# Dynamic convolution, softmax attention and a one-hot routed feed-forward block

A Trainium2 kernel in raw Bass, and a series of changes to it. Each change is traced through the code, then its result is given.

The kernel walks four images, each cut into `NQ = 4` query blocks of 1024 positions, and its bodies overlap the attention of one block with the finishing of the previous one and the preparation of a later image. PE fills three PSUM banks and the `scores` and `z_ps` tensors, ACT computes exponentials and part of the drains, DVE does the other drains, the normalisations and the tap products, Pool copies keys, and SP loads images and stores results. In every body PE, ACT and DVE walk the same slot list, and the per-bank semaphores `filled` and `drained` together with `high_ready` order each fill against its drains. Scores pass through `scores_ready`, `probs_ready` and `pv_done` with a ring of four `probs` slots. A `flag` computed from norm maxima selects a second path that subtracts row maxima before the exponential and, for the first image, repeats the first block's attention.

## The inputs

The reference program's inputs, by name, type and shape:

~~~text
x: float32 [4, 64, 64, 64]
L0_tok_conv1_w: float32 [16, 64]
L0_tok_conv1_b: float32 [16]
L0_tok_bn_gamma: float32 [16]
L0_tok_bn_beta: float32 [16]
L0_tok_bn_mean: float32 [16]
L0_tok_bn_var: float32 [16]
L0_tok_conv2_w: float32 [9, 16]
L0_tok_conv2_b: float32 [9]
L0_attn_Wq: float32 [64, 64]
L0_attn_bq: float32 [64]
L0_attn_Wk: float32 [64, 64]
L0_attn_bk: float32 [64]
L0_attn_Wv: float32 [64, 64]
L0_attn_bv: float32 [64]
L0_ffn_router_w: float32 [32, 64]
L0_ffn_router_b: float32 [32]
L0_ffn_W1: float32 [32, 64, 16]
L0_ffn_b1: float32 [32, 16]
L0_ffn_W2: float32 [32, 16, 64]
L0_ffn_b2: float32 [32, 64]
~~~

## The kernel

This version passes the check below. Parts that the changes do not touch are left out, as marked.

~~~python
import numpy as np
import concourse.bass as bass
from concourse import mybir
from contextlib import ExitStack
from typing import NamedTuple
F32 = mybir.dt.float32
F32R = mybir.dt.float32r
I32 = mybir.dt.int32
ALU = mybir.AluOpType
ACT = mybir.ActivationFunctionType
AX_X = mybir.AxisListType.X
ds = bass.ds
B, C, IMG, W = 4, 64, 64, 64
O, TAPS = 16, 9
D = W
HH = 2
TILES = IMG // HH
S = TILES * 128
QB = 1024
BT = QB // 128
NQ = S // QB
BLOCKS = B * NQ
E, H = 32, 16
FT = E * H // 128
RING = 4
SCALE = float(D) ** -0.5
EPS = 1e-5
BIG = 2.0 ** 100
RSQRT_SEED = float(0x5F3759DF)
SAFE_SCORE = 60.0
NORM_LIMIT = 2 * SAFE_SCORE ** 2 / (SCALE ** 2 * (D + 1))
ONCE = dict(w2c=TAPS * 128, wqm=128, wqb=128, wkm=128, wkb=128,
            w1m=E * H, w1b=E * H, mask=E * H, rm=E, rb=E, wvm=130, wvb=130)
KEPT = dict(ident=128, w1c=128, w2=FT * D, b2=D, desc=E, bn=5, b2c=TAPS, e0=128)
def columns(parts):
    at, out = 0, {}
    for name, n in parts.items():
        out[name] = (at, at + n)
        at += n
    return out, at
ONCE_AT, ONCE_N = columns(ONCE)
KEPT_AT, KEPT_N = columns(KEPT)
SLOTS = {
# ... lines 44 to 51 left out
    9: ["hid0", "hid1"],
    10: ["xt", "hid2"],
    11: ["hid3"],
    12: ["hid4", "hid5"],
    13: ["hid6", "hid7"],
    14: ["o2"],
    15: ["fin", "g0", "g1"],
    16: ["nm0", "nm1"],
}
PRE = ("c1", "tap", "xt", "g", "nm")
SPLIT = ("yt", "xt", "g")
NBANK = 3
def opening_slots():
    taps = [[f"tap{t}@{i}" for t in range(TAPS)] for i in range(NQ + 1)]
    def query_side(i):
        return [f"g0@{i}", f"g1@{i}"], [f"nm0@{i}", f"nm1@{i}"]
    g, nm = query_side(0)
    slots = {-1: ["c1@0", *taps[0], "c1@1", *taps[1][:2], "xt@0", taps[1][2], *g, taps[1][3], *nm]}
    for i in range(1, NQ + 1):
        g, nm = query_side(i - 1) if i > 1 else ([], [])
        s = (i - 1) * BT // 2
        slots[s] = taps[i][2:5] if i > 1 else taps[i][4:5]
        slots[s + 1] = g + taps[i][5:6]
        slots[s + 2] = taps[i][6:7] + nm + taps[i][7:8]
        slots[s + 3] = taps[i][8:] + ([f"c1@{i + 1}", *taps[i + 1][:2], f"xt@{i}"] if i < NQ else [])
    return slots
def base(name):
    return name.split("@")[0]
def other(name, stage):
    return stage + name[len(base(name)):]
class Body:
    def __init__(self, b, lo, hi, attend, post, pre, slots=SLOTS, before=None):
        self.b, self.lo, self.hi = b, lo, hi
        self.attend, self.post, self.pre = attend, post, pre
        self.slots = {g: [n for n in names if (pre if n.startswith(PRE) else post)]
                      for g, names in slots.items()}
        order = [n for g in sorted(self.slots) for n in self.slots[g]]
        self.bank, self.nth, self.high = {}, {}, {}
        self.per_bank, self.per_high = [0] * NBANK, 0
# ... lines 91 to 103 left out
    def fills_before(self, name, qb):
        k = self.bank[name]
        return (qb - self.lo) * self.per_bank[k] + (self.start[k] + self.nth[name])
    def highs_before(self, name, qb):
        return (qb - self.lo) * self.per_high + (self.start_high + self.high[name])
    def filled(self, name, qb):
        return self.fills_before(name, qb) + 1
    def highs(self, name, qb, part=0):
        return self.highs_before(name, qb) + (part + 1)
    def block(self, qb):
        return qb + NQ * self.b
    def posts(self, qb):
        return self.block(qb)
    def prepares(self, name, qb):
        if "@" in name:
            i = int(name.split("@")[1])
            return i // NQ, i % NQ, i + 1
        return self.b + 1, qb, self.block(qb) + (NQ + 1)
# ... lines 122 to 125 left out
def later(count):
    return not isinstance(count, int) or count > 0
def bodies():
    end = {0: [f"{name}@{NQ}" for name in ("xt", "g0", "g1", "nm0", "nm1")]}
    spec = [(0, 0, 1, True, False, True, opening_slots()), (0, 0, 1, False, False, True, end)]
    for b in range(B):
        spec.append((b, 1 if b == 0 else 0, NQ, True, True, b < B - 1))
    spec.append((B, 0, 1, False, True, False))
    out = []
    for s in spec:
        out.append(Body(*s, before=out[-1] if out else None))
    return out
def vit_block_kernel(nc, x, once, kept, out):
# ... lines 139 to 141 left out
    with ExitStack() as ctx:
        def sb(name, shape, dt=F32):
            return ctx.enter_context(nc.sbuf_tensor(name, shape, dt))
        def sem(name):
            return ctx.enter_context(nc.semaphore(name))
# ... lines 147 to 156 left out
        g_low = sb("g_low", [128, S], F32R)
        probs = sb("probs", [128, RING, QB])
        z_sb = sb("z_sb", [128, 512])
        h2 = sb("h2", [128, BT, D])
# ... lines 161 to 163 left out
        pick = sb("pick", [128, BT, E])
        onehot = sb("onehot", [128, BT, E])
        onehot_t = sb("onehot_t", [128, QB], F32R)
        hidden = sb("hidden", [128, FT, QB])
        o2_sb = sb("o2_sb", [128, 512])
        out_sb = sb("out_sb", [128, BT, D])
        centred = sb("centred", [128, BT, D])
        squares = sb("squares", [128, BT, D])
        stat = sb("stat", [128, 8, BT])
        g_square = sb("g_square", [128, 2, 512], F32R)
        ones = sb("ones", [128, 128], F32R)
        norm_max = sb("norm_max", [128, 2, 2 * NQ])
        flag = sb("flag", [128, 1], I32)
        g_tile = sb("g_tile", [128, 2, 128], F32R)
        max4 = sb("max4", [128, 2, 4])
        neg_max = sb("neg_max", [128, TILES])
        diag = sb("diag", [128, 2, 4, 128])
        w = sb("w", [128, KEPT_N])
        conv2_w = sb("conv2_w", [128, TAPS * 128], F32R)
        w1_high = sb("w1_high", [128, E * H], F32R)
        w1_low = sb("w1_low", [128, E * H], F32R)
        mask_w = sb("mask_w", [128, E * H], F32R)
        router_w = sb("router_w", [128, E, 2], F32R)
        wv_w = sb("wv_w", [128, 130])
        wqk = sb("wqk", [64, 2, 128])
# ... lines 189 to 198 left out
        scores = ctx.enter_context(nc.psum_tensor("scores", [128, 2, QB], F32))
        z_ps = ctx.enter_context(nc.psum_tensor("z_ps", [128, 512], F32))
        banks = [ctx.enter_context(nc.psum_tensor(f"bank{k}", [128, 512], F32)) for k in range(NBANK)]
        kept_loaded, once_loaded, once_rest_loaded = sem("kept_loaded"), sem("once_loaded"), sem("once_rest_loaded")
        x_first_loaded = sem("x_first_loaded")
        x_loaded = [sem("x_loaded0"), sem("x_loaded1")]
        qk_weights_ready, a_written, a_high_ready = sem("qk_weights_ready"), sem("a_written"), sem("a_high_ready")
        bn_ready, weights_ready = sem("bn_ready"), sem("weights_ready")
        constants_ready, pool_weights_ready = sem("constants_ready"), sem("pool_weights_ready")
        weights_high_ready = sem("weights_high_ready")
        filled = [sem(f"filled{k}") for k in range(NBANK)]
        drained = [sem(f"drained{k}") for k in range(NBANK)]
        high_ready = sem("high_ready")
        usual = Way(sem("scores_ready"), sem("probs_ready"), sem("pv_done"))
        again = Way(sem("scores_ready_again"), sem("probs_ready_again"), sem("pv_done_again"))
        z_copied = sem("z_copied")
        conv1_low_ready = sem("conv1_low_ready")
        xn_ready, keys_ready, last_keys_ready = sem("xn_ready"), sem("keys_ready"), sem("last_keys_ready")
        y_ready, onehot_ready = sem("y_ready"), sem("onehot_ready")
        out_ready, out_stored, out_sb_free = sem("out_ready"), sem("out_stored"), sem("out_sb_free")
        flag_ready = sem("flag_ready")
        g_tile_ready = sem("g_tile_ready")
        max_scores_ready, max_scores_read = sem("max_scores_ready"), sem("max_scores_read")
        diag_ready, shifted_ready = sem("diag_ready"), sem("shifted_ready")
        shifted_high_ready, shifted_split = sem("shifted_high_ready"), sem("shifted_split")
        block = ctx.enter_context(nc.Block())
        def by_parity(cols):
            return cols.rearrange("p (t a q) -> p t a q", a=2, q=128)
        def each_block(eng, body, run):
            if body.hi - body.lo == 1:
                run(body.lo)
            else:
                with eng.Fori(body.lo, body.hi) as qb:
                    run(qb)
        @block.sync
        def _(sp):
            def load_image(b, lo, hi, loaded):
                for half in range(HH):
                    r0, r1 = max(lo, 1 - half), min(hi, TILES + 2 - half)
                    i0 = half * TILES + r0 - 1
                    sp.dma_start(xin[half * C:(half + 1) * C, b % 2, r0:r1, :],
                                 x[b, :, i0:i0 + r1 - r0, :]).then_inc(loaded, 16)
            def store_block(body, qb):
                img = (qb + (NQ - 1)) // NQ + (body.b - 1)
                row = (qb + (NQ - 1)) % NQ
                sp.wait_ge(out_ready, body.posts(qb))
                for half in range(HH):
                    rows = out.rearrange("b (c h q t) w -> b q h c (t w)", c=C, h=HH, q=NQ)
                    sp.dma_start(rows[ds(img, 1), ds(row, 1), half, :, :].rearrange("b q c n -> (b q c) n"),
                                 out_sb[half * C:(half + 1) * C, :, :].rearrange("c t w -> c (t w)")
                                 ).then_inc(out_stored, 16)
                sp.wait_ge(out_stored, body.posts(qb) * 32)
                sp.sem_inc(out_sb_free, 1)
# ... lines 252 to 259 left out
            for body in rest:
                if 1 <= body.b and body.b + 1 < B:
                    sp.wait_ge(xn_ready, NQ * body.b)
                    load_image(body.b + 1, 0, TILES + 2, x_loaded[(body.b + 1) % 2])
                each_block(sp, body, lambda qb: store_block(body, qb))
# ... lines 265 to 267 left out
        def _(pool):
            P = nc.gpsimd
# ... lines 270 to 288 left out
            def copy_keys(body, name, turn):
                img, qb, count = body.prepares(name, turn)
                pool.wait_ge(xn_ready, count)
                nc.gpsimd.tensor_copy(keys[:, img % 2, ds(qb * BT, BT), :],
                                      xn_block[:, :, :]).then_inc(keys_ready, 1)
            def copy_last_keys(b):
                if b:
                    pool.wait_ge(usual.pv_done, NQ * TILES * b)
                nc.gpsimd.tensor_copy(last_keys[:, :, :], keys[:, b % 2, TILES - 2:, :]).then_inc(last_keys_ready, 1)
            for i in range(NQ):
                copy_keys(opening, f"xt@{i}", 0)
            pool.wait_ge(keys_ready, NQ)
            copy_last_keys(0)
            copy_keys(opening, f"xt@{NQ}", 0)
# ... lines 303 to 308 left out
        def _(pe):
            def fill(body, full, turn):
# ... lines 311 to 319 left out
                if name == "c1":
                    if full == "c1@0":
                        pe.wait_ge(x_first_loaded, 32)
                    else:
                        pe.wait_ge(x_loaded[par], 32 * (img // 2 + 1))
                    last = nc.tensor.matmul(bank[:, :], keep["w1c"], xin[:, par, ds(qb * BT + 1, BT), :],
                                            start=True, stop=True)
# ... lines 327 to 350 left out
                elif name.startswith("g"):
                    c = int(name[1:])
                    xt = other(full, "xt")
                    pe.wait_ge(drained[body.bank[xt]], body.filled(xt, turn))
                    cols = keys_t[:, par, ds(qb * QB + c * 512, 512)]
                    nc.tensor.matmul(bank[:, :], a_high[:, :], cols, start=True, stop=False)
# ... lines 357 to 381 left out
                elif name == "o2":
# ... lines 383 to 387 left out
                    for c in range(2):
                        last = nc.tensor.matmul(bank[64 * c:64 * c + 64, :], keep["b2"],
                                                onehot_t[:, c * 512:(c + 1) * 512].bitcast(F32),
                                                start=False, stop=True)
                else:
                    pe.wait_ge(drained[body.bank["o2"]], body.filled("o2", qb))
                    for j in range(4):
                        last = nc.tensor.transpose(bank[:, j * 128:(j + 1) * 128],
                                                   o2_sb[:, j * 128:(j + 1) * 128], ident)
                last.then_inc(filled[k], 1)
            def score(way, b, kt, qb, block):
                before = block * TILES + (kt - 1)
                if later(before):
                    pe.wait_ge(way.probs_ready, before)
                lhs = keys_t[:, b % 2, kt * 128:(kt + 1) * 128]
                for c in range(2):
                    cols = ds(qb * QB + c * 512, 512)
                    dst = scores[:, kt % 2, c * 512:(c + 1) * 512]
                    nc.tensor.matmul(dst, lhs, g_high[:, cols], start=True, stop=False)
                    last = nc.tensor.matmul(dst, lhs, g_low[:, cols], start=False, stop=True)
                last.then_inc(way.scores_ready, 1)
            def weigh(way, keys_of_tile, kt, block):
                if kt == 0 and later(block):
                    pe.wait_ge(z_copied, block)
                pe.wait_ge(way.probs_ready, block * TILES + (kt + 1))
                for c in range(2):
                    last = nc.tensor.matmul(z_ps[64 * c:64 * c + 64, :], keys_of_tile,
                                            probs[:, kt % RING, c * 512:(c + 1) * 512],
                                            start=(kt == 0), stop=(kt == TILES - 1))
                last.then_inc(way.pv_done, 1)
            def run(body, qb):
                par = body.b % 2
                for name in body.slots.get(-1, []):
                    fill(body, name, qb)
                if body is opening:
                    for name in ("g0@0", "g1@0"):
                        pe.wait_ge(drained[body.bank[name]], body.filled(name, qb))
                for g in range(TILES // 2):
                    if body.attend:
                        if body is opening and g * 2 % BT == 0:
                            name = f"xt@{g * 2 // BT}"
                            pe.wait_ge(drained[body.bank[name]], body.filled(name, qb))
                        score(usual, body.b, 2 * g, qb, body.block(qb))
                        score(usual, body.b, 2 * g + 1, qb, body.block(qb))
                    if g == 0 and body.post:
                        pe.wait_ge(last_keys_ready, (body.block(qb) + (NQ - 1)) // NQ)
                        for u in range(2):
                            weigh(usual, last_keys[:, u, :], TILES - 2 + u, body.block(qb) - 1)
                    for name in body.slots.get(g, []):
                        fill(body, name, qb)
                    if body.attend and g:
                        if body is opening and (2 * g - 2) % BT == 0:
                            pe.wait_ge(keys_ready, (2 * g - 2) // BT + 1)
                        for kt in (2 * g - 2, 2 * g - 1):
                            weigh(usual, keys[:, par, kt, :], kt, body.block(qb))
                for name in body.slots.get(TILES // 2, []):
                    fill(body, name, qb)
            def attend_again():
                for kt in range(TILES):
                    score(again, 0, kt, 0, 0)
                    if 0 < kt < TILES - 1:
                        weigh(again, keys[:, 0, kt - 1, :], kt - 1, 0)
                pe.wait_ge(again.probs_ready, TILES)
            def find_max(b, after):
                def tile(r):
                    for u in range(2):
                        pe.wait_ge(g_tile_ready, (r + 16 * b) * 2 + (u + 1))
                        for part in range(4):
                            before = (r + 16 * b) * 8 + (4 * u + part - 1)
                            if later(before):
                                pe.wait_ge(max_scores_read, before)
                            for c in range(2):
                                k0 = part * QB + c * 512
                                last = nc.tensor.matmul(scores[:, part % 2, c * 512:(c + 1) * 512],
                                                        g_tile[:, u, :], keys_t[:, b % 2, k0:k0 + 512],
                                                        start=True, stop=True)
                            last.then_inc(max_scores_ready, 1)
                def shift(r):
                    for u in range(2):
                        pe.wait_ge(diag_ready, (r + 4 * b) * 2 + (u + 1))
                        before = (r + 4 * b) * 2 + (u - 1)
                        if later(before):
                            pe.wait_ge(shifted_split, before)
                        cols = keys_t[:, b % 2, ds(r * QB + u * 512, 512)]
                        nc.tensor.matmul(banks[u][:, :], a_high[:, :], cols, start=True, stop=False)
                        nc.tensor.matmul(banks[u][:, :], a_low[:, :], cols, start=False, stop=False)
                        nc.tensor.matmul(banks[u][:, :], keep["e0"],
                                         diag[:, u, :, :].rearrange("p j n -> p (j n)"),
                                         start=False, stop=True).then_inc(shifted_ready, 1)
                for k in range(NBANK):
                    pe.wait_ge(drained[k], after.start[k])
                pe.wait_ge(usual.probs_ready, max(TILES * NQ * b, TILES))
                tile(0)
                with pe.Fori(1, TILES // 2) as r:
                    tile(r)
                shift(0)
                with pe.Fori(1, NQ) as r:
                    shift(r)
                pe.wait_ge(max_scores_read, 128 * (b + 1))
                pe.wait_ge(shifted_split, 8 * (b + 1))
            def shift_if_needed(b, after):
                pe.wait_ge(flag_ready, b + 1)
                with pe.If(pe.value_load(flag[0:1, 0:1], min_val=0, max_val=1)):
                    find_max(b, after)
                    if b == 0:
                        attend_again()
                with pe.Else():
                    pe.sem_inc(max_scores_ready, 4 * TILES)
                    pe.sem_inc(shifted_ready, S // 512)
            pe.wait_ge(qk_weights_ready, 1)
            nc.tensor.matmul(z_ps[:, 0:128], wqk[:, 0, :], wqk[:, 1, :], start=True, stop=True).then_inc(a_written, 1)
            pe.wait_ge(kept_loaded, 16)
            run(opening, 0)
            shift_if_needed(0, opening_end)
            run(opening_end, 0)
            for body, before in zip(rest, [opening_end, *rest]):
                if 0 < body.b < B:
                    for name in ("xt", "g0", "g1"):
                        pe.wait_ge(drained[before.bank[name]], before.filled(name, NQ - 1))
                    pe.wait_ge(keys_ready, NQ * (body.b + 1))
                    shift_if_needed(body.b, body)
                each_block(pe, body, lambda qb: run(body, qb))
            run(epilogue, 0)
        @block.scalar
        def _(act):
            def drain(body, full, turn):
                k = body.bank[full]
                bank = banks[k]
                name, qb = base(full), turn
                if name.startswith(PRE):
                    img, qb, prepared = body.prepares(full, turn)
                    par = img % 2
                if name == "c1":
                    act.wait_ge(filled[k], body.filled(full, turn))
                    nc.scalar.activation(conv1_split[:, :], bank[:, :], ACT.Relu, bias=bn[:, 1:2], scale=bn[:, 0:1])
                    nc.scalar.activation(conv1_full[64:128, :], bank[64:128, :], ACT.Relu, bias=bn[64:128, 1:2],
                                         scale=bn[64:128, 0:1]).then_inc(drained[k], 1)
                elif name.startswith(("yt", "xt")):
                    act.wait_ge(filled[k], body.filled(full, turn))
                    dst = by_parity(y_t[0:64, :] if name[0] == "y" else keys_t[0:64, par, ds(qb * QB, QB)])
                    for odd in range(2):
                        nc.scalar.copy(dst[:, :, odd, :], bank[64 * odd:64 * odd + 64, :].rearrange(
                            "p (t q) -> p t q", q=128)).then_inc(high_ready, 1)
                elif name.startswith("g"):
                    act.wait_ge(filled[k], body.filled(full, turn))
                    c = int(name[1:])
                    nc.scalar.activation(g_square[:, c, :], bank[:, :], ACT.Square)
                    nc.scalar.copy(g_high[:, ds(qb * QB + c * 512, 512)], bank[:, :]).then_inc(high_ready, 1)
                elif name.startswith("ot"):
                    act.wait_ge(filled[k], body.filled(full, turn))
                    c = int(name[2:])
                    nc.scalar.copy(onehot_t[0:E, c * 512:(c + 1) * 512], bank[0:E, :]).then_inc(drained[k], 1)
                elif name.startswith("hid"):
                    act.wait_ge(filled[k], body.filled(full, turn))
                    f, c = divmod(int(name[3:]), 2)
                    nc.scalar.activation(hidden[:, f, c * 512:(c + 1) * 512], bank[:, :],
                                         ACT.Relu).then_inc(drained[k], 1)
            def exponentiate(way, kt, block):
                n = block * TILES
                act.wait_ge(way.scores_ready, n + (kt + 1))
                if later(n + (kt + 1 - RING)):
                    act.wait_ge(way.pv_done, n + (kt + 1 - RING))
                nc.scalar.activation(probs[:, kt % RING, :], scores[:, kt % 2, :], ACT.Exp,
                                     scale=SCALE).then_inc(way.probs_ready, 1)
            def run(body, qb):
                for g in range(-1, TILES // 2 + 1):
                    if body.attend and 0 <= g < TILES // 2:
                        for kt in (2 * g, 2 * g + 1):
                            exponentiate(usual, kt, body.block(qb))
                    for name in body.slots.get(g, []):
                        drain(body, name, qb)
            def find_max(b):
                def tile(r, first_tile):
                    for u in range(2):
                        if not first_tile:
                            act.wait_ge(max_scores_ready, (r + 16 * b) * 8 + (4 * u - 4))
                        nc.scalar.copy(g_tile[:, u, :], g_high[:, ds((r * 2 + u) * 128, 128)]
                                       ).then_inc(g_tile_ready, 1)
                def shift(r):
                    for u in range(2):
                        act.wait_ge(shifted_ready, (r + 4 * b) * 2 + (u + 1))
                        nc.scalar.copy(g_high[:, ds(r * QB + u * 512, 512)], banks[u][:, :]
                                       ).then_inc(shifted_high_ready, 1)
                act.drain()
                tile(0, True)
                with act.Fori(1, TILES // 2) as r:
                    tile(r, False)
                with act.Fori(0, NQ) as r:
                    shift(r)
                act.drain()
            def shift_if_needed(b):
                act.wait_ge(flag_ready, b + 1)
                with act.If(act.value_load(flag[0:1, 0:1], min_val=0, max_val=1)):
                    find_max(b)
                    if b == 0:
                        act.wait_ge(usual.pv_done, TILES - 2)
                        for kt in range(TILES):
                            exponentiate(again, kt, 0)
                with act.Else():
                    act.sem_inc(g_tile_ready, TILES)
                    act.sem_inc(shifted_high_ready, S // 512)
            act.wait_ge(once_loaded, 16)
            nc.scalar.copy(conv2_w[:, :], load["w2c"]).then_inc(weights_high_ready, 1)
            act.wait_ge(a_written, 1)
            nc.scalar.copy(a_high[:, :], z_ps[:, 0:128]).then_inc(a_high_ready, 1)
            act.wait_ge(bn_ready, 1)
            run(opening, 0)
            shift_if_needed(0)
# ... lines 596 to 602 left out
        def _(dve):
            V = nc.vector
            def settle():
                dve.drain()
            def wide(v, n):
                return v.unsqueeze(v.ndim).broadcast_to([*v.shape, n])
            def rsqrt(dst, v, half):
                V.tensor_scalar(half.bitcast(I32), v.bitcast(I32), 1, None, ALU.logical_shift_right)
                settle()
                V.tensor_scalar(dst.bitcast(I32), half.bitcast(I32), -1.0, RSQRT_SEED, ALU.mult, ALU.add)
                settle()
                for _ in range(3):
                    V.scalar_tensor_tensor(half, dst, -0.5, dst, ALU.mult, ALU.mult)
                    settle()
                    V.tensor_tensor(half, half, v, ALU.mult)
                    settle()
                    V.scalar_tensor_tensor(dst, half, 1.5, dst, ALU.add, ALU.mult)
                    settle()
            total, var, scratch, rstd = (stat[:, k, :] for k in range(4))
            def normalise(src):
                V.reduce_sum(total, src, AX_X)
                settle()
                V.scalar_tensor_tensor(centred[:, :, :], wide(total, D), -1.0 / D, src, ALU.mult, ALU.add)
                settle()
                V.tensor_tensor(squares[:, :, :], centred[:, :, :], centred[:, :, :], ALU.mult)
                settle()
                V.reduce_sum(total, squares[:, :, :], AX_X)
                settle()
                V.tensor_scalar(var, total, 1.0 / D, EPS, ALU.mult, ALU.add)
                settle()
                rsqrt(rstd, var, scratch)
            def write_normalised(dst):
                return V.tensor_tensor(dst[:, :, 1:D], centred[:, :, 1:D], wide(rstd, D - 1), ALU.mult)
            def residual(body, qb):
                slot = qb + (NQ * (body.b % 2) + 2 * NQ - 1)
                return hres[:, ds(slot % (2 * NQ) * BT, BT), :]
            def layernorm(block, prepared):
                settle()
                normalise(block)
                if later(prepared - 1):
                    dve.wait_ge(keys_ready, prepared - 1)
                write_normalised(xn_block).then_inc(xn_ready, 1)
            def drain(body, full, turn):
# ... lines 646 to 657 left out
                elif name.startswith("tap"):
# ... lines 659 to 667 left out
                    elif t == 0:
                        dve.wait_ge(x_loaded[par], 32 * (img // 2 + 1))
                    dve.wait_ge(filled[k], body.filled(full, turn))
                    V.scalar_tensor_tensor(dst, flt, keep["b2c"][:, t:t + 1], pix, ALU.add,
                                           ALU.mult).then_inc(drained[k], 1)
                    settle()
                    if t:
                        V.tensor_tensor(mine[:, :, lo:hi], mine[:, :, lo:hi], dst, ALU.add)
                    if t == TAPS - 1 and (body is not opening or prepared == NQ + 1):
                        layernorm(mine, prepared)
                elif name.startswith(("yt", "xt")):
                    high, low = (by_parity(y_t[r, :] if name[0] == "y" else keys_t[r, par, ds(qb * QB, QB)])
                                 for r in (slice(0, 64), slice(64, 128)))
                    for odd in range(2):
                        dve.wait_ge(high_ready, body.highs(full, turn, odd))
                        last = V.tensor_tensor(low[:, :, odd, :], bank[64 * odd:64 * odd + 64, :].rearrange(
                            "p (t q) -> p t q", q=128), high[:, :, odd, :].bitcast(F32), ALU.subtract)
                    last.then_inc(drained[k], 1)
                elif name.startswith("g"):
                    cols = ds(qb * QB + int(name[1:]) * 512, 512)
                    dve.wait_ge(high_ready, body.highs(full, turn))
                    V.tensor_tensor(g_low[:, cols], bank[:, :], g_high[:, cols].bitcast(F32),
                                    ALU.subtract).then_inc(drained[k], 1)
                elif name.startswith("nm"):
                    dve.wait_ge(filled[k], body.filled(full, turn))
                    V.reduce_max(norm_max[:, par, ds(qb * 2 + int(name[2:]), 1)], bank[:, :],
                                 AX_X).then_inc(drained[k], 1)
                    if full == f"nm1@{NQ - 1}":
                        raise_flag(0)
                elif name.startswith("pz"):
                    n = int(name[2:])
                    dve.wait_ge(filled[k], body.filled(full, turn))
                    both = bank[:, 0:260].rearrange("p (j a w) -> p j a w", j=2, a=2)
                    rs = stat[:, 4, :].rearrange("p (a j) -> p j a", a=2)[:, 2 * n:2 * n + 2, :]
                    V.reciprocal(rs, both[:, :, :, D])
                    settle()
                    rows = h2[:, :, :].rearrange("p (a j) w -> p j a w", a=2)[:, 2 * n:2 * n + 2]
                    V.tensor_tensor(rows, both[:, :, :, 0:D], wide(rs, D), ALU.mult).then_inc(drained[k], 1)
                    if n:
                        settle()
                        V.tensor_tensor(h2[:, :, :], h2[:, :, :], residual(body, qb), ALU.add)
                        settle()
                        normalise(h2[:, :, :])
                        write_normalised(y_block).then_inc(y_ready, 1)
                elif name == "lg":
                    dve.wait_ge(filled[k], body.filled(full, turn))
                    V.reduce_sum(logits[:, :, :], bank[:, :].rearrange("p (t e s) -> p t e s", t=BT, s=2),
                                 AX_X).then_inc(drained[k], 1)
                    settle()
                    best = stat[:, 5, :]
                    V.reduce_max(best, logits[:, :, :], AX_X)
# ... lines 719 to 731 left out
                elif name == "fin":
# ... lines 733 to 735 left out
                    for a in range(2):
                        tiles = slice(4 * a, 4 * a + 4)
                        last = V.scalar_tensor_tensor(out_sb[:, tiles, :], both[:, :, a, :], 0.0, h2[:, tiles, :],
                                                      ALU.max, ALU.add)
                    last.then_inc(drained[k], 1)
                    settle()
                    V.engine_nop().then_inc(out_ready, 1)
            def run(body, qb):
                if body.post:
                    dve.wait_ge(usual.pv_done, body.posts(qb) * TILES)
                    V.tensor_copy(z_sb[:, :], z_ps[:, :]).then_inc(z_copied, 1)
                for g in range(-1, TILES // 2 + 1):
                    for name in body.slots.get(g, []):
                        drain(body, name, qb)
            def find_max(b):
                def tile(r):
                    for u in range(2):
                        for part in range(4):
                            dve.wait_ge(max_scores_ready, (r + 16 * b) * 8 + (4 * u + part + 1))
                            V.reduce_max(max4[:, u, part:part + 1], scores[:, part % 2, :],
                                         AX_X).then_inc(max_scores_read, 1)
                        settle()
                        V.tensor_reduce(neg_max[:, ds(r * 2 + u, 1)], max4[:, u, :], AX_X, ALU.max, negate=True)
                def shift(r):
                    for u in range(2):
                        if later((r + 4 * b) * 2 + (u - 1)):
                            dve.wait_ge(shifted_ready, (r + 4 * b) * 2 + (u - 1))
                        V.tensor_tensor(diag[:, u, :, :], ident.unsqueeze(1).broadcast_to([128, 4, 128]),
                                        wide(neg_max[:, ds((r * 2 + u) * 4, 4)], 128), ALU.mult
                                        ).then_inc(diag_ready, 1)
                    for u in range(2):
                        cols = ds(r * QB + u * 512, 512)
                        dve.wait_ge(shifted_high_ready, (r + 4 * b) * 2 + (u + 1))
                        V.tensor_tensor(g_low[:, cols], banks[u][:, :], g_high[:, cols].bitcast(F32),
                                        ALU.subtract).then_inc(shifted_split, 1)
                with dve.Fori(0, TILES // 2) as r:
                    tile(r)
                settle()
                shift(0)
                with dve.Fori(1, NQ) as r:
                    shift(r)
            def raise_flag(b):
                worst = stat[:, 6, 0:1]
                settle()
                V.reduce_max(worst, norm_max[:, b % 2, :], AX_X)
                settle()
                V.tensor_scalar(flag[:, :], worst, NORM_LIMIT, None, ALU.is_gt).then_inc(flag_ready, 1)
            def shift_if_needed(b):
                if b:
                    raise_flag(b)
                dve.wait_ge(flag_ready, b + 1)
                with dve.If(dve.value_load(flag[0:1, 0:1], min_val=0, max_val=1)):
                    find_max(b)
                with dve.Else():
                    dve.sem_inc(max_scores_read, 4 * TILES)
                    dve.sem_inc(diag_ready, S // 512)
                    dve.sem_inc(shifted_split, S // 512)
            for par in range(2):
                V.memset(xin[0:64, par, 0:1, :], 0.0)
                V.memset(xin[64:128, par, TILES + 1:TILES + 2, :], 0.0)
            dve.wait_ge(kept_loaded, 16)
            V.tensor_scalar(bn[:, 2:3], keep["bn"][:, 4:5], EPS, None, ALU.add)
            V.tensor_tensor(bn[:, 5:6], keep["bn"][:, 0:1], keep["bn"][:, 1:2], ALU.subtract)
            settle()
            rsqrt(bn[:, 3:4], bn[:, 2:3], bn[:, 4:5])
            V.tensor_tensor(bn[:, 0:1], bn[:, 3:4], keep["bn"][:, 2:3], ALU.mult)
            settle()
            V.scalar_tensor_tensor(bn[:, 1:2], bn[:, 5:6], bn[:, 0:1], keep["bn"][:, 3:4], ALU.mult,
                                   ALU.add).then_inc(bn_ready, 1)
            dve.wait_ge(once_loaded, 16)
            V.tensor_tensor(wqk[:, 0, :], load["wqm"][0:64], load["wqb"][0:64], ALU.subtract)
            V.tensor_tensor(wqk[:, 1, :], load["wkm"][0:64], load["wkb"][0:64],
# ... lines 808 to 812 left out
            dve.wait_ge(a_high_ready, 1)
            V.tensor_tensor(a_low[:, :], z_ps[:, 0:128], a_high[:, :].bitcast(F32), ALU.subtract)
            settle()
            V.engine_nop().then_inc(weights_ready, 1)
# ... lines 817 to 826 left out
def _pack(parts, at, n):
    buf = np.zeros((128, n), np.float32)
    for name, a in parts.items():
        lo, hi = at[name]
        buf[:a.shape[0], lo:hi] = a.reshape(a.shape[0], -1)
    return buf
def _less_row0(w, bias):
    main, base = np.array(w), np.zeros_like(w)
    main[0] = bias
    base[1:] = w[0:1]
    return main, base
def kernel(**inputs):
# ... lines 839 to 847 left out
    def twice(m, axis):
        return np.concatenate([m, m], axis)
    def value_diag(m, one):
        v = np.zeros((128, 130), np.float32)
        for k in range(2):
            v[64 * k:64 * k + 64, 65 * k:65 * k + 64] = m
            v[64 * k, 65 * k + 64] = one
        return v
# ... lines 856 to 872 left out
    kept = _pack(dict(ident=np.eye(128, dtype=np.float32), w1c=w1c.reshape(128, 128), w2=w2,
                      b2=a["L0_ffn_b2"], desc=np.tile(np.arange(E, 0, -1, dtype=np.float32), (128, 1)),
                      bn=np.tile(bn, (8, 1)), b2c=np.tile(a["L0_tok_conv2_b"][order], (128, 1)), e0=e0),
# ... lines 876 to 878 left out
    args = [nc.dram_tensor(n, v.shape, F32, kind="ExternalInput").ap() for n, v in arrays.items()]
    out = nc.dram_tensor("out_dram", (B, S, D), F32, kind="ExternalOutput").ap()
# ... lines 881 to 884 left out
~~~

## The check

Each version is built for the chip and then run in the instruction-level simulator with its race detector on. The run must end, and the outputs must be finite and agree with the reference within bounds. A version can fail by a data race (a PSUM bank conflict among them), a semaphore race, a deadlock, NaN or inf, wrong values, a read of memory that it has not written, or a refusal by the build. The simulator fills memory that was never written with NaN and refuses most reads of bytes that still belong to an earlier tile.

## Change 1, to the kernel above

~~~diff
--- before.py
+++ after.py
@@ -790,9 +790,6 @@
                     dve.sem_inc(max_scores_read, 4 * TILES)
                     dve.sem_inc(diag_ready, S // 512)
                     dve.sem_inc(shifted_split, S // 512)
-            for par in range(2):
-                V.memset(xin[0:64, par, 0:1, :], 0.0)
-                V.memset(xin[64:128, par, TILES + 1:TILES + 2, :], 0.0)
             dve.wait_ge(kept_loaded, 16)
             V.tensor_scalar(bn[:, 2:3], keep["bn"][:, 4:5], EPS, None, ALU.add)
             V.tensor_tensor(bn[:, 5:6], keep["bn"][:, 0:1], keep["bn"][:, 1:2], ALU.subtract)
~~~

The change deletes the DVE memsets that zero row 0 of `xin[0:64]` and row `TILES + 1` of `xin[64:128]` for both parities. Two things are to be checked: whether every row of `xin` that the `c1` fills and the `tap` drains read is written by `load_image` or another instruction first, and whether the image's top and bottom border rows still enter the convolution as zeros.

`load_image` takes `r0 = max(lo, 1 - half)` and `r1 = min(hi, TILES + 2 - half)`. With `TILES = 32`, half 0 gets rows 1 to 33 of `xin[0:64]` and half 1 gets rows 0 to 32 of `xin[64:128]`. Row 0 of the first half and row 33 of the second lie outside every load, and the deleted lines named exactly these two. A `c1` fill reads `ds(qb * BT + 1, BT)`, rows 1 to 32 over the four blocks, which the loads cover. A `tap` drain multiplies by `pix` over all `BT` rows, since `mine[:, :, lo:hi]` clips columns only. For block 0 the taps one row up cover rows 0 to 7, and for block 3 the taps one row down cover rows 26 to 33.

The zeros of the border came from the deleted memsets. In image 0's first block, drained by DVE in slot -1, an upward tap finds row 0 loaded on partitions 64 to 127 with image row 31, and never written on partitions 0 to 63. The simulator refuses such a read, and a chip would multiply whatever SBUF held.

Verdict: it reads memory that it has not written, or goes out of bounds.

Result: the version read memory that it had not written, or went out of bounds.

~~~text
RuntimeError: Attempt to read data for sbuf tensor xin (id: 6) accessed memory that's partially uninitialized
~~~

## Change 2, to the kernel above

~~~diff
--- before.py
+++ after.py
@@ -70,10 +70,10 @@
     for i in range(1, NQ + 1):
         g, nm = query_side(i - 1) if i > 1 else ([], [])
         s = (i - 1) * BT // 2
-        slots[s] = taps[i][2:5] if i > 1 else taps[i][4:5]
-        slots[s + 1] = g + taps[i][5:6]
-        slots[s + 2] = taps[i][6:7] + nm + taps[i][7:8]
-        slots[s + 3] = taps[i][8:] + ([f"c1@{i + 1}", *taps[i + 1][:2], f"xt@{i}"] if i < NQ else [])
+        slots[s + 0] = taps[i][2:6] if i > 1 else taps[i][4:6]
+        slots[s + 1] = taps[i][6:8] + g
+        slots[s + 2] = taps[i][8:] + ([f"c1@{i + 1}", *taps[i + 1][:2]] if i < NQ else [])
+        slots[s + 3] = nm + ([f"xt@{i}"] if i < NQ else [])
     return slots
 def base(name):
     return name.split("@")[0]
@@ -173,6 +173,7 @@
         g_square = sb("g_square", [128, 2, 512], F32R)
         ones = sb("ones", [128, 128], F32R)
         norm_max = sb("norm_max", [128, 2, 2 * NQ])
+        first_scale = sb("first_scale", [128, 1])
         flag = sb("flag", [128, 1], I32)
         g_tile = sb("g_tile", [128, 2, 128], F32R)
         max4 = sb("max4", [128, 2, 4])
@@ -216,7 +217,7 @@
         xn_ready, keys_ready, last_keys_ready = sem("xn_ready"), sem("keys_ready"), sem("last_keys_ready")
         y_ready, onehot_ready = sem("y_ready"), sem("onehot_ready")
         out_ready, out_stored, out_sb_free = sem("out_ready"), sem("out_stored"), sem("out_sb_free")
-        flag_ready = sem("flag_ready")
+        flag_ready, first_scale_ready = sem("flag_ready"), sem("first_scale_ready")
         g_tile_ready = sem("g_tile_ready")
         max_scores_ready, max_scores_read = sem("max_scores_ready"), sem("max_scores_read")
         diag_ready, shifted_ready = sem("diag_ready"), sem("shifted_ready")
@@ -542,7 +543,7 @@
                     f, c = divmod(int(name[3:]), 2)
                     nc.scalar.activation(hidden[:, f, c * 512:(c + 1) * 512], bank[:, :],
                                          ACT.Relu).then_inc(drained[k], 1)
-            def exponentiate(way, kt, block):
+            def exponentiate(way, kt, block, scale=SCALE):
                 n = block * TILES
                 act.wait_ge(way.scores_ready, n + (kt + 1))
                 if later(n + (kt + 1 - RING)):
~~~

The change regroups the `tap`, `g`, `nm`, `c1` and `xt` fills within `opening_slots` and declares `first_scale`, `first_scale_ready` and a `scale` parameter, all unused. Two things are to be checked: whether each `xt` and `c1` fill in the new order waits only on work that the engines reach without it, and whether each `nm` fill reads `g_square` before the next `g` drain overwrites it.

`Body` flattens `slots` in slot order, and PE, ACT and DVE all walk `body.slots.get(g, [])`, so one list orders fills and drains. With `s` = 0, 4, 8, slot `s + 2` holds `tap8@i`, `c1@{i+1}` and two taps of the next block, and slot `s + 3` holds `nm` (none for `s` = 0), then `xt@i`. A `c1` fill waits on `x_loaded[par]`, raised by SP. The nine taps of block i all precede `xt@i`, and its `layernorm` asks for `keys_ready` of i, which Pool gives after the earlier block's `xn_ready`. PE needs `xt@1`, `xt@2`, `xt@3` at groups 4, 8, 12, and they sit in slots 3, 7, 11. Taps, `c1` and `xt` consume no `g` or `nm` result, so moving those later starves nothing.

ACT overwrites `g_square[:, c, :]` only after `filled[k]` of the next `g`. The list gives `g@0`, `nm@0` in slot -1, then `g` in 5, 9, 13 and `nm` in 7, 11, 15. The Trainium skill, "TensorE: Matmul & The Clock Gate", states that matmuls complete in program order, so a finished `g` fill means the preceding `nm` fill has finished reading.

Verdict: it passes the check.

Result: the version passed the check.

## Change 3, on top of change 2

~~~diff
--- before.py
+++ after.py
@@ -549,12 +549,14 @@
                 if later(n + (kt + 1 - RING)):
                     act.wait_ge(way.pv_done, n + (kt + 1 - RING))
                 nc.scalar.activation(probs[:, kt % RING, :], scores[:, kt % 2, :], ACT.Exp,
-                                     scale=SCALE).then_inc(way.probs_ready, 1)
+                                     scale=scale).then_inc(way.probs_ready, 1)
             def run(body, qb):
                 for g in range(-1, TILES // 2 + 1):
                     if body.attend and 0 <= g < TILES // 2:
                         for kt in (2 * g, 2 * g + 1):
-                            exponentiate(usual, kt, body.block(qb))
+                            if body is opening and kt == 0:
+                                act.wait_ge(first_scale_ready, 1)
+                            exponentiate(usual, kt, body.block(qb), first_scale[:, 0:1] if body is opening else SCALE)
                     for name in body.slots.get(g, []):
                         drain(body, name, qb)
             def find_max(b):
@@ -695,6 +697,13 @@
                                  AX_X).then_inc(drained[k], 1)
                     if full == f"nm1@{NQ - 1}":
                         raise_flag(0)
+                    elif full == "nm1@0":
+                        worst = stat[:, 7, 0:1]
+                        settle()
+                        V.reduce_max(worst, norm_max[:, 0, 0:2], AX_X)
+                        settle()
+                        V.tensor_scalar(first_scale[:, :], worst, NORM_LIMIT, SCALE, ALU.is_le,
+                                        ALU.mult).then_inc(first_scale_ready, 1)
                 elif name.startswith("pz"):
                     n = int(name[2:])
                     dve.wait_ge(filled[k], body.filled(full, turn))
~~~

The change makes DVE compute `first_scale` after `nm1@0`, either `SCALE` or zero, and makes ACT wait for it and scale the opening block's exponentials by it. Two things are to be checked: whether DVE reaches the increment of `first_scale_ready` without needing anything ACT does after its wait, and whether a zero in `first_scale` always comes with a `flag` that makes `attend_again` recompute that block.

`nm1@0` is the last name in slot -1. ACT drains slot -1 at `g = -1` and reaches `act.wait_ge(first_scale_ready, 1)` only at `g = 0`. PE issues every slot -1 fill before its first `score`, and DVE's drains in that slot need those fills, ACT's slot -1 drains and SP's loads; block 0's `layernorm` skips its `keys_ready` wait. None of these lies behind the new wait, so the single increment meets the single wait. The `settle()` calls separate the `norm_max` write, `worst` and its use. `scale` may be a per-partition [128,1] operand, as the Trainium skill states in "ScalarE: Activation LUTs".

`first_scale` is `(worst <= NORM_LIMIT) * SCALE` with `worst` over `norm_max[:, 0, 0:2]`. `raise_flag(0)` tests `> NORM_LIMIT` over all eight columns, which include those two, so a maximum that gives zero also gives `flag` 1; the branch already takes partition 0 to speak for all. Beside PE's `attend_again`, ACT then runs `exponentiate(again, kt, 0)` with the default `SCALE` for all 32 tiles, and `weigh` of tile 0 has `start=True`, so the sum made with scale zero is replaced.

Verdict: it passes the check.

Result: the version passed the check.

## Change 4, on top of change 2

~~~diff
--- before.py
+++ after.py
@@ -549,12 +549,14 @@
                 if later(n + (kt + 1 - RING)):
                     act.wait_ge(way.pv_done, n + (kt + 1 - RING))
                 nc.scalar.activation(probs[:, kt % RING, :], scores[:, kt % 2, :], ACT.Exp,
-                                     scale=SCALE).then_inc(way.probs_ready, 1)
+                                     scale=scale).then_inc(way.probs_ready, 1)
             def run(body, qb):
                 for g in range(-1, TILES // 2 + 1):
                     if body.attend and 0 <= g < TILES // 2:
                         for kt in (2 * g, 2 * g + 1):
-                            exponentiate(usual, kt, body.block(qb))
+                            if body is opening and kt == 0:
+                                act.wait_ge(first_scale_ready, 1)
+                            exponentiate(usual, kt, body.block(qb), first_scale[:, 0:1] if body is opening else SCALE)
                     for name in body.slots.get(g, []):
                         drain(body, name, qb)
             def find_max(b):
~~~

The change makes ACT wait on `first_scale_ready` before the opening block's first exponential and use `first_scale` as the scale of that block. Two things are to be checked: whether some instruction increments `first_scale_ready` to 1 without depending on ACT passing this wait, and whether `first_scale` is written with the intended scale on all 128 partitions before `exponentiate` reads it.

`first_scale_ready` was declared, unused, in the version it starts from. The diff adds `act.wait_ge(first_scale_ready, 1)` and no `then_inc` or `sem_inc` for it, so the count stays 0 against a wait for 1. ACT stops at `g = 0` before the exponential of `kt = 0`, and `probs_ready` stays 0. PE issues `score` for tiles 0 and 1 without a wait, because `before` is -1 and 0, then fills `tap4@1` and `tap5@1` of slot 0. At `g = 1` `score` of tile 2 has `before` = 1 and waits for `probs_ready` of 1. The fills `tap6@1`, `tap7@1` in slot 1 and `tap8@1` in slot 2 lie behind it, so DVE cannot complete block 1, `xn_ready` does not reach 2, and Pool stops in `copy_keys` for `xt@1`. Nobody left can release ACT.

`first_scale` has a declaration and a reader, and the diff gives it no writer, so the scale would come from unwritten memory. That second fault is never met, since the wait stands before the activation that reads it. Every compute engine ends up parked.

Verdict: it deadlocks.

Result: the version deadlocked.

~~~text
DeadlockException: Deadlock detected!
simulate(): machine quiescent with 31 timeline(s) still parked — deadlock:
  core 0 I-230: parked on SemWait { wait: SyncWait { sync_type: semaphore, id: 129, ant_name: Some("xn_ready"), wait_mode: sem_ge_imm, wait_value: Some(2), wait_reg: None }, receive_overhead_ns: 35 }
  core 0 I-232: parked on DeviceAcquire { device: Engine { engine: Pool, component: WAIT_STAGE }, role: OTHER, parts: DeviceParts { mask: 65535, mode: 0 } }
  core 0 I-234: parked on DeviceAcquire { device: Engine { engine: Pool, component: WAIT_STAGE }, role: OTHER, parts: DeviceParts { mask: 65535, mode: 0 } }
  core 0 I-236: parked on DeviceAcquire { device: Engine { engine: Pool, component: WAIT_STAGE }, role: OTHER, parts: DeviceParts { mask: 65535, mode: 0 } }
[cut]
~~~

## Change 5, on top of change 3

~~~diff
--- before.py
+++ after.py
@@ -543,20 +543,18 @@
                     f, c = divmod(int(name[3:]), 2)
                     nc.scalar.activation(hidden[:, f, c * 512:(c + 1) * 512], bank[:, :],
                                          ACT.Relu).then_inc(drained[k], 1)
-            def exponentiate(way, kt, block, scale=SCALE):
+            def exponentiate(way, kt, block):
                 n = block * TILES
                 act.wait_ge(way.scores_ready, n + (kt + 1))
                 if later(n + (kt + 1 - RING)):
                     act.wait_ge(way.pv_done, n + (kt + 1 - RING))
                 nc.scalar.activation(probs[:, kt % RING, :], scores[:, kt % 2, :], ACT.Exp,
-                                     scale=scale).then_inc(way.probs_ready, 1)
+                                     scale=SCALE).then_inc(way.probs_ready, 1)
             def run(body, qb):
                 for g in range(-1, TILES // 2 + 1):
                     if body.attend and 0 <= g < TILES // 2:
                         for kt in (2 * g, 2 * g + 1):
-                            if body is opening and kt == 0:
-                                act.wait_ge(first_scale_ready, 1)
-                            exponentiate(usual, kt, body.block(qb), first_scale[:, 0:1] if body is opening else SCALE)
+                            exponentiate(usual, kt, body.block(qb))
                     for name in body.slots.get(g, []):
                         drain(body, name, qb)
             def find_max(b):
~~~

The change returns ACT to the constant `SCALE` for every block and drops its wait on `first_scale_ready`, while DVE still computes `first_scale`. Two things are to be checked: whether `attend_again` replaces whatever the opening block left in `probs` and `z_ps` before a result uses it when `flag` is set, and whether the remaining DVE writes to `stat[:, 7, 0:1]` and `first_scale` disturb no other reader.

The opening body weighs tiles 0 to 29 into `z_ps`, leaving `usual.pv_done` at 30. DVE copies `z_ps` only at `posts(qb) * TILES`, 32 for block 1, so nothing reads that sum yet. With `flag` set, ACT waits for `usual.pv_done` of `TILES - 2` before the first repeated exponential, so `probs` has been read. `attend_again` rescores 32 tiles and weighs 0 to 29. Tile 0 has `start=True`, which overwrites the old contents, as the Trainium skill states for the first matmul of a group in "PSUM — Partial Sum Buffer". PE then waits for `again.probs_ready` of 32, so tiles 30 and 31, weighed by the body of block 1 from `last_keys`, use repeated probabilities in slots 2 and 3. On a chip even an overflow in the opening block is discarded.

`first_scale` now has a DVE writer and no ACT reader, and the one increment of its semaphore meets no wait. `stat` rows 0 to 3 serve `normalise`, 4 `pz`, 5 `lg` and 6 `raise_flag`. The write to row 7 happens once, at `nm1@0`, when the opening body has run no `pz` or `lg`, and `norm_max` is only read.

Verdict: it passes the check.

Result: the version passed the check.

## Change 6, on top of change 3

~~~diff
--- before.py
+++ after.py
@@ -407,15 +407,17 @@
                     nc.tensor.matmul(dst, lhs, g_high[:, cols], start=True, stop=False)
                     last = nc.tensor.matmul(dst, lhs, g_low[:, cols], start=False, stop=True)
                 last.then_inc(way.scores_ready, 1)
+            def into_z(keys_of_tile, kt):
+                for c in range(2):
+                    last = nc.tensor.matmul(z_ps[64 * c:64 * c + 64, :], keys_of_tile,
+                                            probs[:, kt % RING, c * 512:(c + 1) * 512],
+                                            start=(kt == 0), stop=(kt == TILES - 1))
+                return last
             def weigh(way, keys_of_tile, kt, block):
                 if kt == 0 and later(block):
                     pe.wait_ge(z_copied, block)
                 pe.wait_ge(way.probs_ready, block * TILES + (kt + 1))
-                for c in range(2):
-                    last = nc.tensor.matmul(z_ps[64 * c:64 * c + 64, :], keys_of_tile,
-                                            probs[:, kt % RING, c * 512:(c + 1) * 512],
-                                            start=(kt == 0), stop=(kt == TILES - 1))
-                last.then_inc(way.pv_done, 1)
+                into_z(keys_of_tile, kt).then_inc(way.pv_done, 1)
             def run(body, qb):
                 par = body.b % 2
                 for name in body.slots.get(-1, []):
@@ -444,6 +446,8 @@
                 for name in body.slots.get(TILES // 2, []):
                     fill(body, name, qb)
             def attend_again():
+                for kt in (TILES - 2, TILES - 1):
+                    into_z(keys[:, 0, kt, :], kt)
                 for kt in range(TILES):
                     score(again, 0, kt, 0, 0)
                     if 0 < kt < TILES - 1:
@@ -487,7 +491,7 @@
                 pe.wait_ge(max_scores_read, 128 * (b + 1))
                 pe.wait_ge(shifted_split, 8 * (b + 1))
             def shift_if_needed(b, after):
-                pe.wait_ge(flag_ready, b + 1)
+                pe.wait_ge(flag_ready, NQ * (b + 1))
                 with pe.If(pe.value_load(flag[0:1, 0:1], min_val=0, max_val=1)):
                     find_max(b, after)
                     if b == 0:
~~~

The change moves the `z_ps` matmuls into `into_z`, adds two such calls at the start of `attend_again`, and raises the PE's `flag_ready` threshold to `NQ * (b + 1)`. Two things are to be checked: whether `flag_ready` reaches that threshold for each `b` before the PE must proceed, and whether the added `into_z` calls read finished `probs` slots and leave nothing in the final `z_ps` sum.

`raise_flag` increments `flag_ready` by 1, and it runs once per image: for image 0 in the drain of `nm1@3`, for later ones from DVE's own `shift_if_needed(b)`. After the opening body the count is 1. ACT and DVE wait for `b + 1` = 1 and pass, but PE now waits for `NQ * 1` = 4. With `flag` 0 they take `Else` and go on to `opening_end`, whose first name is `xt@4`. ACT's drain waits on `filled[k]` of that fill, which PE issues only in `run(opening_end, 0)`, after its wait. DVE waits for `high_ready` above the 16 that four `xt` and eight `g` drains gave, and ACT must supply it. The next `raise_flag` lies behind this DVE drain, so 1 never becomes 4. With `flag` 1 ACT and DVE would wait in `find_max` for PE's `max_scores_ready`.

The added `into_z` calls follow `usual.probs_ready` of 32 in `find_max`, so `probs` slots 2 and 3 are finished. They increment nothing, and the repeated tile 0 with `start=True` discards their sum. That place holds, but PE never gets to it.

Verdict: it deadlocks.

Result: the version deadlocked.

~~~text
DeadlockException: Deadlock detected!
simulate(): machine quiescent with 17 timeline(s) still parked — deadlock:
  core 0 I-4297: parked on SemWait { wait: SyncWait { sync_type: semaphore, id: 114, ant_name: Some("filled0"), wait_mode: sem_ge_imm, wait_value: Some(25), wait_reg: None }, receive_overhead_ns: 8 }
  core 0 I-4298: parked on DeviceAcquire { device: Engine { engine: Activation, component: WAIT_STAGE }, role: OTHER, parts: DeviceParts { mask: 65535, mode: 0 } }
  core 0 I-4300: parked on DeviceAcquire { device: Engine { engine: Activation, component: WAIT_STAGE }, role: OTHER, parts: DeviceParts { mask: 65535, mode: 0 } }
  core 0 I-4301: parked on DeviceAcquire { device: Engine { engine: Activation, component: WAIT_STAGE }, role: OTHER, parts: DeviceParts { mask: 65535, mode: 0 } }
[cut]
~~~
